# A change to a kernel

A Trainium2 kernel in raw Bass. Each change is traced through the code before it is run; then its result is given, and at the end why.

## The inputs

From the reference program:

~~~python
kernel_name = 'mk_prb_d1_jaxref_r8_a4b6ab'
~~~

The reference program's inputs, by name, type and shape:

~~~text
L0_attn_hidden_states: float32 [4, 256, 256]
L0_attn_w_qkv: float32 [256, 8192]
L0_attn_w_z: float32 [256, 4096]
L0_attn_w_b: float32 [256, 32]
L0_attn_w_a: float32 [256, 32]
L0_attn_w_out: float32 [4096, 256]
L0_attn_conv_w: float32 [8192, 4]
L0_attn_dt_bias: float32 [32]
L0_attn_A_log: float32 [32]
L0_attn_norm_weight: float32 [128]
L0_ffn_router_w: float32 [256, 8]
L0_ffn_w1: float32 [8, 256, 1024]
L0_ffn_w2: float32 [8, 512, 256]
L0_ffn_w_gate: float32 [256, 1024]
L0_ffn_w_up: float32 [256, 1024]
L0_ffn_w_down: float32 [1024, 256]
~~~

## The kernel

This version passes the check below. Parts that the changes do not touch are left out, as marked.

~~~python
from contextlib import ExitStack
import concourse.bass as bass
from concourse import mybir
F32 = mybir.dt.float32
F32R = mybir.dt.float32r
I32 = mybir.dt.int32
U32 = mybir.dt.uint32
ALU = mybir.AluOpType
ACT = mybir.ActivationFunctionType
P = 128
B, S, D = 4, 256, 256
T = B * S
NT = T // P
KD = D // P
HK, HV = 16, 32
REP = HV // HK
E, F = 8, 512
ES = 1024 // F
# ... lines 19 to 30 left out
def at_least(eng, sem, per_group, group, count):
    value = group * per_group + count
    if isinstance(value, int) and value <= 0:
# ... lines 34 to 37 left out
def build(nc, x, w_heads, w_out, w_b, w_a, dt_bias, A_log, norm_w, router_w, w_up, w_down, out):
    n_dram = nc.dram_tensor("n_scratch", (4, REP * B * 3, C32, C32), F32).ap()
    r_dram = nc.dram_tensor("r_scratch", (4, 2 * REP * B, C32, C32), F32).ap()
    eg_dram = nc.dram_tensor("eg_scratch", (HK, REP * B * EC), F32).ap()
    with ExitStack() as ctx:
        def sb(name, shape, dt=F32, where=ctx):
            return where.enter_context(nc.sbuf_tensor(name, shape, dt))
        def sem(name, where=ctx):
            return where.enter_context(nc.semaphore(name))
        passed = sem("waits_passed")
        acc = sb("acc", [P, NT, D])
        xhi = sb("xhi", [P, KD, T], F32R)
        xlo = sb("xlo", [P, KD, T], F32R)
        start = sb("start", [P, EC])
        ident = start[:, 0:P]
# ... lines 53 to 58 stand in the diff
        taps = [sb("taps0", [P, 2 + REP, KS])]
        head_w_in = sem("head_weights_in")
        head_w_hi = sem("head_hi_made")
        head_w_lo = sem("head_lo_made")
        NB = 2 * T // P + E - 1
        xs_dram = nc.dram_tensor("xs_scratch", (NB * P, D), F32).ap()
        ys_dram = nc.dram_tensor("ys_scratch", (NB * P, D), F32).ap()
        with ExitStack() as c2:
            w1a = sb("w1a", [P, E, KD, 2 * F], F32, c2)
            w2a = sb("w2a", [P, E, FJ, D], F32, c2)
            w2s = sb("w2s", [P, ES, FJ, D], F32, c2)
            w1hi = sb("w1hi", [P, KD, 2 * F], F32R, c2)
            w1lo = sb("w1lo", [P, KD, 2 * F], F32R, c2)
            hid = sb("hid", [P, FJ, T], F32, c2)
            sg = [sb(f"sg{i}", [P, 512], F32, c2) for i in range(2)]
            xn = sb("xn", [P, NT, D], F32, c2)
# ... lines 75 to 81 left out
            nega = sb("nega", [P, 1], F32, c2)
            nw = sb("nw", [P, 1], F32, c2)
            st = sb("st", [P, NT, 6], F32, c2)
            mv = sb("mv", [P, NT, 2], F32, c2)
            rstd = sb("rstd", [P, NT], F32, c2)
            earlier = sb("earlier", [P, P], F32, c2)
            every = sb("every", [P, P], F32, c2)
            iota_i = sb("iota_i", [P, NB], I32, c2)
            iota_f = sb("iota_f", [P, NB], F32, c2)
            full = sb("full", [P, E], F32, c2)
            within = sb("within", [P, E, NT], F32, c2)
            lg = sb("lg", [P, NT, E], F32, c2)
            top = sb("top", [P, NT, 8], F32, c2)
# ... lines 95 to 101 stand in the diff
            upto = sb("upto", [P, E, NT], F32, c2)
            over = sb("over", [P, E, E], F32, c2)
            nblk = sb("nblk", [P, E], F32, c2)
# ... lines 105 to 111 stand in the diff
            xT = hid[:, 0:KD, :]
            xsT = [sb(f"xsT{i}", [P, KD, P], F32, c2) for i in range(2)]
# ... lines 114 to 120 stand in the diff
            px = [c2.enter_context(nc.psum_tensor(f"px{i}", [P, 512], F32)) for i in range(2)]
            pT = [bank[:] for bank in pg + pu]
            pL = pd[0][:, 0:NT * (E + HV)].rearrange("p (t e) -> p t e", e=E + HV)
            pA = px[0][:, 0:S]
            pR = px[1]
            x_in = sem("x_in", c2)
            small_in = sem("small_in", c2)
            blank = sem("blank_rows_out", c2)
            shared_in = [sem(f"shared_weights_in{i}", c2) for i in range(ES)]
            expert_in = sem("expert_weights_in", c2)
            dve = sem("setup_dve_done", c2)
            act = sem("setup_act_done", c2)
            pool = sem("setup_pool_done", c2)
# ... lines 134 to 141 left out
            w_lo = sem("shared_lo_made", c2)
            g_full = sem("gate_full", c2)
            u_full = sem("up_full", c2)
            silu_done = sem("silu_done", c2)
            h_made = sem("hidden_made", c2)
            d_full = sem("down_full", c2)
            d_added = sem("down_added", c2)
            scattered = sem("rows_scattered", c2)
            xs_in = [sem(f"block_rows_in{i}", c2) for i in range(NT)]
            xt_full = sem("block_turned", c2)
            xt_made = sem("block_turned_made", c2)
            ht_full = sem("block_hidden_turned", c2)
            ht_made = sem("block_hidden_made", c2)
# ... lines 155 to 162 stand in the diff
            SHARED = [(s, j, half) for s in range(ES) for half in range(2) for j in range(FJ)]
            NS = len(SHARED)
            ROUTED = 16 + 2 * NT
            N_ABS, N_SP = 2, 17
            with nc.Block() as block:
                @block.sync
                def _(sp):
                    sp.dma_start(xn[:], x.rearrange("b (h p) d -> p (b h) d", p=P)).then_inc(x_in, 16)
                    for s in range(ES):
                        sp.dma_start(w1a[:, E - ES + s], w_up[E + s]).then_inc(shared_in[s], 16)
                        sp.dma_start(w2s[:, s], w_down[E + s]).then_inc(shared_in[s], 16)
                        if s == 0:
                            sp.dma_start(wrb[:, :, 0:E], router_w.rearrange("(k p) e -> p k e", p=P)).then_inc(small_in, 16)
# ... lines 176 to 182 left out
                    for e in range(E - ES):
                        sp.dma_start(w1a[:, e], w_up[e]).then_inc(expert_in, 16)
                        sp.dma_start(w2a[:, e], w_down[e]).then_inc(expert_in, 16)
                        if e == 1:
                            sp.wait_ge(pool, 6)
                            for h in range(D // P):
                                sp.dma_start(xs_dram.rearrange("(j p) d -> p j d", p=P)[:, :, h * P:(h + 1) * P],
                                             start[:, P:S].unsqueeze(1).to_broadcast([P, NB, P])).then_inc(blank, 16)
                    for s in range(ES):
# ... lines 192 to 195 left out
                        sp.dma_start(w1a[:, e], w_up[e]).then_inc(expert_in, 16)
# ... lines 197 to 201 left out
                    sp.wait_ge(decay_act, 4)
                    for b in range(B):
                        sp.dma_start(eg_dram.rearrange("g (r b n) -> b (g r) n", r=REP, b=B)[b],
                                     egx[b * HV:(b + 1) * HV]).then_inc(eg_out, 16)
                    for j in range(NB):
                        if j + NT < NB:
                            sp.wait_ge(xt_full, j + 1)
                            sp.dma_start(xn[:, j % NT, :], xs_dram[(j + NT) * P:(j + NT + 1) * P]).then_inc(xs_in[j % NT], 16)
                        if j >= 4:
                            sp.wait_ge(y_made, j - 3)
                            sp.dma_start(ys_dram[(j - 4) * P:(j - 3) * P], yb[j % 2]).then_inc(ys_out[j % 2], 16)
                    for j in range(NB - 4, NB):
# ... lines 214 to 219 stand in the diff
                    gp.memset(ones[:], 1.0).then_inc(pool, 1)
                    gp.memset(every[:], 1.0).then_inc(pool, 1)
                    gp.iota(iota_i[:], pattern=[[1, NB]], base=0, channel_multiplier=0).then_inc(pool, 1)
                    gp.wait_ge(pool, 1)
                    for tile in (start[:, 0:P], start[:, S:EC]):
                        gp.affine_select(out=tile, in_=tile, compare_op=ALU.not_equal, fill=1.0, base=0,
                                         pattern=[[-1, P]], channel_multiplier=1).then_inc(pool, 1)
                    gp.wait_ge(pool, 3)
                    gp.affine_select(out=earlier[:], in_=every[:], compare_op=ALU.is_gt, fill=0.0, base=0,
                                     pattern=[[1, P]], channel_multiplier=-1).then_inc(pool, 1)
                    gp.memset(full[:], 1.0).then_inc(pool, 1)
                    gp.memset(within[:], 1.0).then_inc(pool, 1)
# ... lines 232 to 234 left out
                    gp.tensor_copy(acc[:], xn[:]).then_inc(acc_in, 1)
                    def split(s):
                        gp.wait_ge(w_hi, s + 1)
                        if s:
                            gp.wait_ge(u_full, s * NS // ES)
                        gp.tensor_tensor(w1lo[:], w1a[:, E - ES + s], w1hi[:].bitcast(F32), ALU.subtract).then_inc(w_lo, 1)
                    split(0)
                    gp.wait_ge(blank, 16 * (D // P))
                    gp.wait_ge(route, ROUTED)
                    for i in range(2 * NT):
                        gp.indirect_dma_start(out=xs_dram, out_offset=bass.IndirectOffsetOnAxis(ap=posi[:, i:i + 1], axis=0),
                                              in_=xn[:, i % NT, :], in_offset=None).then_inc(scattered, 16)
                    split(1)
                    gp.wait_ge(head_w_in, 16)
                    gp.tensor_copy(taps[0][:], wraw[:, KD * NBLK * P:].rearrange("p (c k) -> p c k", k=KS)).then_inc(head_w_lo, 1)
# ... lines 250 to 260 stand in the diff
                        a.wait_ge(shared_in[s], 32)
                        if s:
                            a.wait_ge(u_full, s * NS // ES)
                        a.copy(w1hi[:], w1a[:, E - ES + s]).then_inc(w_hi, 1)
                    a.wait_ge(dve, 2 * NT + 1)
                    a.activation(rstd[:], rstd[:], ACT.Sqrt).then_inc(act, 1)
                    hi(0)
                    for n in range(4):
                        a.wait_ge(pe, n + 1)
                        a.copy(xT[:, n // 2, (n % 2) * 512:(n % 2 + 1) * 512], pT[n]).then_inc(act, 1)
                    for n in range(4):
                        a.copy(xhi[:, n // 2, (n % 2) * 512:(n % 2 + 1) * 512], pT[n]).then_inc(act, 1)
                    a.wait_ge(pe, 5)
# ... lines 274 to 276 left out
                    for n, (s, j, half) in enumerate(SHARED):
# ... lines 278 to 283 left out
                        if n == 2:
                            a.wait_ge(route, 2 * NT + 3)
                            a.activation(s12[:, 0, :], gap[:], ACT.Sigmoid).then_inc(act, 1)
                            a.activation(s12[:, 1, :], gap[:], ACT.Sigmoid, scale=-1.0).then_inc(act, 1)
# ... lines 288 to 303 left out
                    for j in range(NB):
# ... lines 305 to 309 left out
                    turned(NB - 1)
                @block.vector
                def _(v):
# ... lines 313 to 317 left out
                    def choose():
# ... lines 319 to 331 left out
                        step(v.tensor_tensor(either[:], chosen[:, 0], chosen[:, 1], ALU.add))
                    def locate():
                        v.wait_ge(counted, 1)
                        step(v.tensor_copy(tiles[:], pR[:, NT * E:2 * NT * E].rearrange("p (t e) -> p e t", e=E)))
                        step(v.tensor_tensor_scan(upto[:].rearrange("p e t -> p (e t)"), within[:].rearrange("p e t -> p (e t)"),
                                                  tiles[:].rearrange("p e t -> p (e t)"), 0.0, ALU.mult, ALU.add))
                        step(v.scalar_tensor_tensor(out=over[:], in0=iota_f[:, 0:E].unsqueeze(1).to_broadcast([P, E, E]),
                                                    scalar=float(P), in1=upto[:, :, NT - 1:NT].to_broadcast([P, E, E]),
                                                    op0=ALU.mult, op1=ALU.is_lt))
                        step(v.tensor_reduce(nblk[:], over[:], mybir.AxisListType.X, ALU.add))
                        step(v.tensor_tensor_scan(blkend[:], full[:], nblk[:], 0.0, ALU.mult, ALU.add))
                        v.tensor_tensor(upto[:], upto[:], tiles[:], ALU.subtract)
                        v.tensor_tensor(past[:], iota_f[:].unsqueeze(2).to_broadcast([P, NB, E]),
                                        blkend[:].unsqueeze(1).to_broadcast([P, NB, E]), ALU.is_ge)
                        step(v.tensor_tensor(nblk[:], blkend[:], nblk[:], ALU.subtract))
                        v.tensor_reduce(bexpf[:], past[:], mybir.AxisListType.X, ALU.add)
                        step(v.tensor_tensor(place[:], pR[:, 0:NT * E].rearrange("p (t e) -> p t e", e=E),
                                             upto[:].rearrange("p e t -> p t e"), ALU.add))
                        step(v.scalar_tensor_tensor(out=place[:], in0=nblk[:].unsqueeze(1).to_broadcast([P, NT, E]),
                                                    scalar=float(P), in1=place[:], op0=ALU.mult, op1=ALU.add))
                        step(v.tensor_tensor(chosen[:], chosen[:],
                                             place[:].rearrange("p t e -> p (t e)").unsqueeze(1).to_broadcast([P, 2, NT * E]), ALU.mult))
                        v.tensor_scalar(bexp[:], bexpf[:], float(E - 1), None, ALU.min)
                        step(v.tensor_reduce(posf[:], chosen[:].rearrange("p r (t e) -> p (r t) e", e=E),
                                             mybir.AxisListType.X, ALU.add))
                        step(v.tensor_copy(posi[:], posf[:]))
# ... lines 358 to 363 left out
                    def softplus(part):
                        if part == 0:
                            v.wait_ge(pe, 6)
                            soften(v.tensor_scalar(y, pA, dtb[:], None, ALU.add))
                            soften(v.scalar_tensor_tensor(out=u, in0=y, scalar=-1.0, in1=y, op0=ALU.mult, op1=ALU.max))
                        elif part == 1:
                            v.wait_ge(decay_act, 2)
                            soften(v.tensor_scalar(z2, u, 2.0, None, ALU.add))
                            soften(v.reciprocal(ratio[:], z2))
                            soften(v.tensor_tensor(ratio[:], ratio[:], u, ALU.mult))
                            soften(v.tensor_tensor(z2, ratio[:], ratio[:], ALU.mult))
                            soften(v.tensor_scalar(pp, z2, 1.0 / LOG1P, None, ALU.mult))
                        elif part == 2:
                            for odd in range(LOG1P - 2, 1, -2):
                                soften(v.scalar_tensor_tensor(out=pp, in0=pp, scalar=1.0 / odd, in1=z2,
                                                              op0=ALU.add, op1=ALU.mult))
                        elif part == 3:
                            soften(v.scalar_tensor_tensor(out=pp, in0=pp, scalar=1.0, in1=ratio[:], op0=ALU.add, op1=ALU.mult))
                            soften(v.tensor_scalar(pp, pp, 2.0, None, ALU.mult))
                            soften(v.scalar_tensor_tensor(out=pp, in0=y, scalar=0.0, in1=pp, op0=ALU.max, op1=ALU.add))
                            soften(v.tensor_scalar(nega[:], nega[:], -1.0, None, ALU.mult))
# ... lines 385 to 388 left out
                    def add(n):
                        v.wait_ge(d_full, n + 1)
                        if n == 0:
                            v.wait_ge(acc_in, 1)
                        if n >= NT // 2:
                            v.wait_ge(d_added, n - NT // 2 + 1)
                        t = 2 * n % NT
                        v.tensor_tensor(acc[:, t:t + 2, :].rearrange("p t d -> p (t d)"), pd[n % 2][:],
                                        acc[:, t:t + 2, :].rearrange("p t d -> p (t d)"), ALU.add).then_inc(d_added, 1)
# ... lines 398 to 404 left out
                    v.tensor_scalar(rstd[:], mv[:, :, 1], EPS_LN, None, ALU.add).then_inc(dve, 1)
# ... lines 406 to 409 left out
                    for t in range(NT):
                        ins = v.tensor_scalar(xn[:, t, :], xn[:, t, :], mv[:, t, 0:1], rstd[:, t:t + 1],
                                              ALU.subtract, ALU.mult)
# ... lines 413 to 422 left out
                    choose()
                    v.tensor_scalar(nwneg[:], nw[:], -1.0, None, ALU.mult).then_inc(dve, 1)
                    for n, (s, j, half) in enumerate(SHARED):
                        v.wait_ge(u_full, n + 1)
                        v.wait_ge(silu_done, n + 1)
                        if half == 0 and j == 0 and s:
                            v.wait_ge(d_full, 2)
                        if half == 1 and j == 0 and s:
                            v.wait_ge(d_full, 4)
                        v.tensor_tensor(hid[:, j, half * 512:(half + 1) * 512], pu[n % 2][:], sg[n % 2][:], ALU.mult).then_inc(h_made, 1)
                        if n == 0:
                            locate()
# ... lines 435 to 446 stand in the diff
                        v.wait_ge(xt_full, j + 1)
                        if j > 1:
                            v.wait_ge(u_full, NS + j - 1)
                        v.tensor_copy(xsT[j % 2][:], px[0][:, 0:D].rearrange("p (k t) -> p k t", k=KD)).then_inc(xt_made, 1)
                    def result(j):
                        v.wait_ge(y_full, j + 1)
                        if j > 1:
                            v.wait_ge(ys_out[j % 2], 16 * (j // 2))
                        v.tensor_copy(yb[j % 2], px[1][:, 0:D]).then_inc(y_made, 1)
                    turned(0)
                    turned(1)
                    add(6)
                    add(7)
                    v.wait_ge(eg_out, 16 * B)
                    for j in range(NB):
                        v.wait_ge(u_full, NS + j + 1)
                        v.wait_ge(silu_done, NS + j + 1)
                        if j > 1:
                            v.wait_ge(ht_full, j - 1)
                        v.tensor_tensor(hb[j % 2], pu[j % 2][:], sg[j % 2][:], ALU.mult).then_inc(h_made, 1)
                        if j + 2 < NB:
                            turned(j + 2)
                        if j >= 2:
# ... lines 470 to 484 stand in the diff
                    te.wait_ge(dve, DVE_XN)
                    for n in range(4):
                        for t in range(4):
                            ins = te.transpose(pT[n][:, t * P:(t + 1) * P],
                                               xn[:, (n % 2) * 4 + t, (n // 2) * P:(n // 2 + 1) * P], ident)
                        ins.then_inc(pe, 1)
                    te.wait_ge(small_in, 12 * 16)
                    te.wait_ge(act, ACT_XT)
                    for t in range(NT):
                        for k in range(KD):
                            ins = te.matmul(pL[:, t, :], xT[:, k, t * P:(t + 1) * P], wrb[:, k, :],
                                            start=(k == 0), stop=(k == KD - 1))
# ... lines 497 to 502 left out
                    te.wait_ge(act, ACT_XHI)
                    te.wait_ge(dve, N_LO)
                    def up(n):
                        s, j, half = SHARED[n]
                        cols = slice(half * 512, (half + 1) * 512)
                        if n % (NS // ES) == 0:
                            te.wait_ge(w_hi, s + 1)
                            te.wait_ge(w_lo, s + 1)
                        for bank, f0, made, released in ((pg, 0, g_full, silu_done), (pu, F, u_full, h_made)):
                            if n > 1:
                                te.wait_ge(released, n - 1)
                            for k in range(KD):
                                w = (slice(None), k, slice(f0 + j * P, f0 + (j + 1) * P))
                                te.matmul(bank[n % 2][:], w1hi[w], xhi[:, k, cols], start=(k == 0), stop=False)
                                te.matmul(bank[n % 2][:], w1hi[w], xlo[:, k, cols], start=False, stop=False)
                                ins = te.matmul(bank[n % 2][:], w1lo[w], xhi[:, k, cols], start=False, stop=(k == KD - 1))
                            ins.then_inc(made, 1)
                    def down(n):
                        s, half = n // (NT // 2), n % (NT // 2) // 2
                        if n == 0:
                            te.wait_ge(act, ACT_XHI + 1)
                            te.wait_ge(route, 1)
                        te.wait_ge(h_made, s * NS // ES + (half + 1) * FJ)
                        if n > 1:
                            te.wait_ge(d_added, n - 1)
                        for i in range(2):
                            t = 2 * n % NT + i
                            for j in range(FJ):
                                ins = te.matmul(pd[n % 2][:, i * D:(i + 1) * D], hid[:, j, t * P:(t + 1) * P], w2s[:, s, j, :],
                                                start=(j == 0), stop=(j == FJ - 1))
                        ins.then_inc(d_full, 1)
# ... lines 534 to 542 left out
                    def block_up(j, e):
                        te.wait_ge(xt_made, j + 1)
                        for bank, f0, made, released in ((pg, 0, g_full, silu_done), (pu, F, u_full, h_made)):
                            te.wait_ge(released, NS + j - 1)
                            for k in range(KD):
                                ins = te.matmul(bank[j % 2][:], xsT[j % 2][:, k, :],
                                                w1a[:, bass.ds(e, 1), k, f0:f0 + F].rearrange("p o f -> p (o f)"),
# ... lines 550 to 560 left out
                    def block_down(j, e):
                        te.wait_ge(ht_made, j + 1)
                        if j:
                            te.wait_ge(y_made, j)
                        else:
                            te.wait_ge(route, ROUTED)
                        for i in range(FJ):
                            ins = te.matmul(px[1][:, 0:D], hbT[j % 2][:, i * P:(i + 1) * P],
                                            w2a[:, bass.ds(e, 1), i, :].rearrange("p o d -> p (o d)"),
                                            start=(i == 0), stop=(i == FJ - 1))
                        ins.then_inc(y_full, 1)
                    up(0)
                    up(1)
                    te.wait_ge(route, 2 * NT + 5)
                    te.matmul(pR[:, 0:NT * E], earlier[:], either[:], start=True, stop=True)
# ... lines 576 to 588 stand in the diff
                    turn_rows(0)
                    turn_rows(1)
                    down(6)
                    down(7)
                    te.wait_ge(expert_in, 16 * 2 * E)
                    own = {}
                    for j in range(NB + 2):
                        if j < NB:
                            own[j] = te.value_load(bexp[0:1, j:j + 1], min_val=0, max_val=E - 1)
                            block_up(j, own[j])
                        if 1 <= j <= NB:
                            turn_hidden(j - 1)
                        if j + 2 < NB:
# ... lines 602 to 604 left out
        with ExitStack() as c3:
# ... lines 606 to 608 left out
            wo = sb("wo", [P, REP, D], F32, c3)
# ... lines 610 to 613 left out
            gated = sb("gated", [P, REP, T], F32, c3)
# ... lines 615 to 619 left out
            rk2 = sb("rk2", [P, NT], F32, c3)
            wneg = sb("wneg", [P, NT, REP], F32, c3)
            ssk = sb("ssk", [P, NT], F32, c3)
            nm = [sb(f"nm{i}", [P, BH, 2, EC], F32, c3) for i in range(2)]
            halves = [sb(f"halves{i}", [P, NM * C64], F32, c3) for i in range(2)]
            rb = halves[0][C64:P].rearrange("p (i c) -> p i c", c=C32)
            p2 = halves[0][0:C64].rearrange("p (m t) -> p m t", t=C64)
            prod = halves[1][C64:P, 0:256]
            t64 = halves[1][0:C64].rearrange("p (m t) -> p m t", t=C64)
            rf = sb("rf", [P, NM, P], F32, c3)
            an = sb("an", [P, NM, P], F32, c3)
            zz = an
            tc2 = sb("tc2", [P, NM, C32], F32, c3)
# ... lines 633 to 638 stand in the diff
            ra = [c3.enter_context(nc.psum_tensor(f"ra{i}", [P, 512], F32)) for i in range(2)]
            rv = [c3.enter_context(nc.psum_tensor(f"rv{i}", [P, 512], F32)) for i in range(2)]
            wo_in = sem("w_out_in", c3)
            eg_in = sem("decays_in", c3)
            pj_full = sem("proj_full", c3)
            tap_made = sem("first_tap_made", c3)
            conv_step = sem("conv_step", c3)
            silu_made = sem("kqv_made", c3)
            z_made = sem("z_made", c3)
            sq_made = sem("kq_squares_made", c3)
            small = sem("key_scales", c3)
            sk_made = sem("key_norms_made", c3)
            kk_full = sem("kk_full", c3)
# ... lines 652 to 656 left out
            elim = sem("elimination_step", c3)
# ... lines 658 to 670 left out
            ORDER = ("K0 P4 P5 SA TR0 K1 SO P6 OUT0 OUT1 K2 TR1 TR2 TR3 P7 OUT2 P8 OUT3 P9 P10 OUT4 P11 LA1 K3 LA2 P0 P1 "
                     "LB1_0 LB1_1 LB2_0 LB2_1 OUT5 U1_0 OUT6 U1_1 OUT7 SQ N21_0 N21_1 U2_0 U2_1 P2 O0 VT0 O1 P3 VT1 O2 O3 "
                     "VT2 VT3").split()
            ORDER_A = ("P4 P5 TR0 S4 P6 W SO TR1 TR2 S5 P7 P8 TR3 P9 SQ S6 P10 LA1 P11 LA2 P0 LB1_0 LB1_1 S7 LB2_0 LB2_1 P1 "
                       "U1_0 SK U1_1 S0 U2_0 U2_1 P2 VT0 O0 S1 O1 P3 VT1 O2 O3 VT2 VT3 S2 S3").split()
            ORDER_V = ("K0 P4 K1 SO P5 P6 OUT0 OUT1 P7 OUT2 K2 LA1 K3 P0 OUT3 OUT4 OUT5 OUT6 OUT7 SQ N21_0 N21_1 P1 P2 O0 O1 "
# ... lines 677 to 681 left out
            EARLY = {"W", "P0", "P1", "P2", "P3", "S0", "S1", "S2", "S3"}
# ... lines 683 to 687 left out
            class Iteration:
                def __init__(self, b, odd, order, early=True, front=True, back=True, tail=True):
# ... lines 690 to 699 left out
                    counted = isinstance(b, int)
# ... lines 701 to 712 left out
                def a_before(self, item):
                    if isinstance(self.b, int) and self.b <= 0:
                        return AFIRST if self.b == 0 and kind(item) in FRONT else 0
                    return AFIRST + APER * (self.b - 1) + FULL_A[item] + 1
                def v_before(self, item):
                    if isinstance(self.b, int) and self.b <= 0:
# ... lines 719 to 746 left out
            def _(sp):
                def load_weights(n):
# ... lines 749 to 751 left out
                    sp.dma_start(wraw[:], w_heads[bass.ds(n, 1)].rearrange("o p f -> p (o f)")).then_inc(head_w_in, 16)
                def load_decays(n):
                    at_least(sp, nm_made, 16, n, 0)
                    sp.dma_start(eg[:].rearrange("p r b s -> p (r b s)"),
                                 eg_dram[bass.ds(n, 1), :].rearrange("o n -> (o n)").partition_broadcast(P)).then_inc(eg_in, 16)
                def load_w_out(n, it):
                    sp.wait_ge(v_free, it.v("OUT7"))
                    apart(sp, passed)
                    sp.dma_start(wo[:], w_out[bass.ds(n, 1)].rearrange("o p r d -> p (o r) d")).then_inc(wo_in, 16)
# ... lines 761 to 773 left out
                def blocks_back(n, it):
                    if isinstance(n, int) and n == 0:
# ... lines 776 to 789 left out
                def run(it):
# ... lines 791 to 801 left out
                    if "OUT7" in it.vpos and "O3" not in it.vpos:
                        out_v = out.rearrange("b (h p) d -> p (b h) d", p=P)
                        for t in range(0, NT, 4):
                            sp.wait_ge(v_free, it.v(f"OUT{t + 3}"))
                            sp.dma_start(out_v[:, t:t + 4, :], acc[:, t:t + 4, :]).then_inc(out_sem, 16)
# ... lines 807 to 809 left out
            def _(gp):
# ... lines 811 to 820 left out
                def eliminate(n, it):
# ... lines 822 to 825 left out
                    gp.memset(rb.rearrange("p i c -> p (i c)")[:, 0:C32 * C32:C32 + 1], 1.0).then_inc(elim, 1)
                    count = 1
                    for t in range(C32 - 2, 0, -1):
                        w = C32 - 1 - t
                        tmp = prod[:, 0:t * w].rearrange("p (i c) -> p i c", c=w)
                        gp.wait_ge(elim, n * NELIM + count)
                        gp.tensor_tensor(tmp, rb[:, 0:t, t:t + 1].to_broadcast([4 * NM, t, w]),
                                         rb[:, t:t + 1, t + 1:].to_broadcast([4 * NM, t, w]), ALU.mult).then_inc(elim, 1)
                        gp.wait_ge(elim, n * NELIM + count + 1)
                        gp.tensor_tensor(rb[:, 0:t, t + 1:], rb[:, 0:t, t + 1:], tmp, ALU.add).then_inc(elim, 1)
                        count += 2
                gp.memset(rf[:], 0.0).then_inc(init, 1)
                gp.memset(t64, 0.0).then_inc(init, 1)
# ... lines 839 to 844 stand in the diff
                    if "K3" in it.items:
                        eliminate(it.b + 1, it)
                iterations(gp, run, ["W", "K3"])
            @block.scalar
            def _(a):
                def split_hi(n, par):
                    a.wait_ge(head_w_in, 16 * n + 16)
                    at_least(a, pj_full, 12, n, -12)
                    a.copy(whi[par][:], wraw[:, 0:KD * NBLK * P].rearrange("p (k f) -> p k f", k=KD)).then_inc(head_w_hi, 1)
                def tap(n, par, j):
                    a.wait_ge(pj_full, 12 * n + j + 1)
                    if j == 0:
                        a.wait_ge(head_w_lo, 2 * n + 1)
# ... lines 858 to 876 left out
                def run(it):
                    b, odd, items = it.b, it.odd, it.items
                    n, par = b + 1, 1 - odd
                    for item in items:
# ... lines 881 to 886 left out
                                gate(n, par, it, j)
                            else:
                                tap(*group(it, j), j)
                        elif k == "S":
                            silu(group(it, number(item))[0], it, number(item))
                        elif item == "SQ":
                            a.wait_ge(silu_made, 8 * n + 4)
                            if "SO" in it.vpos:
                                a.wait_ge(v_full, it.v("SO"))
                            a.activation(sq[:, 0:B, :], kq[:, :, 1, :], ACT.Square).then_inc(sq_made, 1)
                        elif item == "SK":
                            a.wait_ge(small, 16 * n + 14)
                            at_least(a, a_free, 1, it.a_before("VT3"), 0)
# ... lines 900 to 905 stand in the diff
                            a.wait_ge(a_full, it.a(item))
                            bank = it.abank[item]
                            a.copy(p1[0:C32].rearrange("p m t -> p (m t)"), bank[0:C32, :])
                            a.copy(p1[C64:C64 + C32].rearrange("p m t -> p (m t)"), bank[C64:C64 + C32, :]).then_inc(a_free, 1)
                        elif item == "LA2":
                            a.wait_ge(a_full, it.a(item))
                            bank = it.abank[item][:].rearrange("p (m t) -> p m t", t=C32)
                            a.copy(rf[0:C32, :, C32:C64], bank[0:C32])
                            a.copy(t64[C32:C64, :, 0:C32], bank[C32:C64])
                            a.copy(rf[C64:C64 + C32, :, C64 + C32:P], bank[C64:C64 + C32]).then_inc(a_free, 1)
                        elif k == "LB2":
                            i = number(item)
                            a.wait_ge(a_full, it.a(item))
# ... lines 919 to 924 left out
                        elif k in ("U1", "U2"):
                            i, c = number(item), int(k == "U2")
                            a.wait_ge(a_full, it.a(item))
                            a.copy(zz[:, c * BH + 4 * i:c * BH + 4 * i + 4, :], it.abank[item][:].rearrange("p (m t) -> p m t", t=P)).then_inc(a_free, 1)
# ... lines 929 to 948 left out
            def _(v):
                def convolve(n, par, j):
                    v.wait_ge(tap_made, 8 * n + j + 1)
                    for s in range(1, KS):
# ... lines 953 to 955 left out
                        v.scalar_tensor_tensor(out=y, in0=pj[j % 2][:, :, 0:S - s],
                                               scalar=taps[par][:, piece(j)[0], KS - 1 - s:KS - s], in1=y,
                                               op0=ALU.mult, op1=ALU.add).then_inc(conv_step, 1)
                def decays(n, par, b_):
# ... lines 960 to 962 left out
                    for r in range(REP):
                        decay = eg[:, r, b_, :]
                        v.tensor_tensor_scan(decay, decay, start[:], 0.0, ALU.mult, ALU.add).then_inc(decay_made, 1)
                    v.wait_ge(kk_full, B * n + b_ + 1)
                    for c, bank in ((0, pk1), (1, pk2)):
                        t = 2 * b_ + c
                        v.tensor_tensor_reduce(out=nm[par][:, REP * b_, 0, c * P:(c + 1) * P], in0=bank[:, 0, 0:P], in1=ident,
                                               scale=1.0, scalar=EPS_L2, op0=ALU.mult, op1=ALU.add,
                                               accum_out=sk[:, t:t + 1]).then_inc(small, 1)
                    two = slice(2 * b_, 2 * b_ + 2)
                    v.wait_ge(small, count + 2)
                    v.reciprocal(rk2[:, two], sk[:, two]).then_inc(small, 1)
                    v.wait_ge(small, count + 3)
                    v.scalar_tensor_tensor(out=wneg[:, two], in0=beta[:, bass.ds(n, 1), two, :].rearrange("p o t r -> p (o t) r"),
                                           scalar=-1.0, in1=rk2[:, two].unsqueeze(2).to_broadcast([P, 2, REP]),
                                           op0=ALU.mult, op1=ALU.mult).then_inc(small, 1)
                    v.wait_ge(small, count + 4)
                    for r in range(REP):
                        v.wait_ge(decay_made, 2 * B * n + 2 * b_ + r + 1)
                        bh = b_ * REP + r
                        for c, bank, lo, hi in ((0, pk1, 0, S), (1, pk2, S, EC)):
                            w = hi - lo
# ... lines 985 to 990 stand in the diff
                    if not isinstance(b, int) or b >= 0:
# ... lines 992 to 997 stand in the diff
                            v.wait_ge(v_full, it.v(item))
                            v.tensor_scalar(sqe[par][:], it.vbank[item][:, 0:NT], EPS_L2, EPS_RMS * P,
                                            ALU.add, ALU.mult).then_inc(v_free, 1)
                        elif k == "K":
                            decays(n, par, number(item))
                        elif item == "LA1":
                            v.wait_ge(back_in, 64 * b + 64)
                            v.transpose(t64[0:C32, :, 0:C32], rf[0:C32, :, 0:C32]).then_inc(tt_made, 1)
                            v.transpose(t64[C32:C64, :, C32:C64], rf[C32:C64, :, C32:C64]).then_inc(tt_made, 1)
                            v.transpose(tc2[C64:C64 + C32], rf[C64:C64 + C32, :, C64:C64 + C32]).then_inc(tt_made, 1)
                        elif k == "N21":
                            i = number(item)
                            v.wait_ge(v_full, it.v(item))
                            part = vn[:, BH + 4 * i:BH + 4 * i + 4, :]
                            v.tensor_tensor(part, it.vbank[item][:].rearrange("p (m t) -> p m t", t=P), part, ALU.add).then_inc(v_free, 1)
                        elif k == "O":
# ... lines 1014 to 1019 left out
                            v.scalar_tensor_tensor(out=gated[:, :, i * S:(i + 1) * S],
                                                   in0=it.vbank[item][:].rearrange("p (r s) -> p r s", r=2),
                                                   scalar=nwneg[:, 0:1], in1=zs[odd][:, :, i * S:(i + 1) * S],
                                                   op0=ALU.mult, op1=ALU.mult).then_inc(v_free, 1)
                        elif item == "SO":
                            v.wait_ge(v_full, it.v(item))
                            v.scalar_tensor_tensor(out=f2[:], in0=it.vbank[item][:, 0:NT * REP].rearrange("p (t r) -> p t r", r=REP),
                                                   scalar=1.0 / P, in1=sqe[par][:].unsqueeze(2).to_broadcast([P, NT, REP]),
                                                   op0=ALU.mult, op1=ALU.add).then_inc(v_free, 1)
                        elif k == "OUT":
# ... lines 1030 to 1036 left out
                            v.scalar_tensor_tensor(out=acc[:, t, :], in0=bank[:, 0:D], scalar=fr[:, t, 0:1], in1=acc[:, t, :],
                                                   op0=ALU.mult, op1=ALU.add).then_inc(acc_step, 1)
                            v.wait_ge(acc_step, NT * (b - 1) + t + 1)
                            v.scalar_tensor_tensor(out=acc[:, t, :], in0=bank[:, D:2 * D], scalar=fr[:, t, 1:2], in1=acc[:, t, :],
                                                   op0=ALU.mult, op1=ALU.add).then_inc(v_free, 1)
                iterations(v, run, ORDER_V)
            @block.tensor
            def _(te):
# ... lines 1045 to 1072 left out
                def run(it):
                    b, odd, items = it.b, it.odd, it.items
                    n, par = b + 1, 1 - odd
                    for item in items:
# ... lines 1077 to 1109 left out
                        elif item == "LA1":
                            if isinstance(b, int) and b == 0:
# ... lines 1112 to 1158 left out
                        elif k == "N21":
# ... lines 1160 to 1162 left out
                            for q in range(4):
                                s = 4 * i + q
                                ins = te.matmul(bank[:, q * P:(q + 1) * P], nm[odd][:, s, 0, P:S], zz[:, s, :], start=True, stop=True)
                            ins.then_inc(v_full, 1)
                        elif k == "O":
# ... lines 1168 to 1170 left out
                            for r in range(REP):
                                s = i * REP + r
                                te.matmul(bank[:, r * S:(r + 1) * S], zz[:, s, :], nm[odd][:, s, 1, 0:S], start=True, stop=False)
                                ins = te.matmul(bank[:, r * S + P:(r + 1) * S], zz[:, BH + s, :], nm[odd][:, s, 1, S:EC],
# ... lines 1175 to 1185 left out
                        elif k == "OUT":
# ... lines 1187 to 1189 left out
                            for r in range(REP):
                                ins = te.matmul(bank[:, r * D:(r + 1) * D], gated[:, r, t * P:(t + 1) * P], wo[:, r, :],
# ... lines 1192 to 1194 left out
def kernel(L0_attn_hidden_states, L0_attn_w_qkv, L0_attn_w_z, L0_attn_w_b, L0_attn_w_a, L0_attn_w_out, L0_attn_conv_w,
# ... lines 1196 to 1206 left out
    w = np.concatenate([blocks(wqkv, HK, 1), blocks(wqkv, 0, 1), blocks(wqkv, 2 * HK, REP), blocks(L0_attn_w_z, 0, REP)], axis=3)
    c = np.concatenate([conv_blocks(cw, HK, 1), conv_blocks(cw, 0, 1), conv_blocks(cw, 2 * HK, REP)], axis=2)
    w_heads = np.concatenate([w.reshape(HK, P, -1), c.reshape(HK, P, -1)], axis=2)
    w_out = np.asarray(L0_attn_w_out).reshape(HK, REP, P, D).transpose(0, 2, 1, 3)
    gate = np.asarray(L0_ffn_w_gate).reshape(D, ES, F)
    up = np.asarray(L0_ffn_w_up).reshape(D, ES, F)
    shared = np.concatenate([gate, up], axis=2).transpose(1, 0, 2)
    w_up = np.concatenate([np.asarray(L0_ffn_w1), shared]).reshape(EA, KD, P, 2 * F).transpose(0, 2, 1, 3)
    w_down = np.concatenate([np.asarray(L0_ffn_w2), np.asarray(L0_ffn_w_down).reshape(ES, F, D)])
    w_down = w_down.reshape(EA, FJ, P, D).transpose(0, 2, 1, 3)
# ... lines 1217 to 1225 left out
    out = nc.dram_tensor("out", (B, S, D), F32, kind="ExternalOutput").ap()
# ... lines 1227 to 1229 left out
~~~

## The check

Each version is built for the chip and then run in the instruction-level simulator with its race detector on. The run must end, and the outputs must be finite and agree with the reference within bounds. A version can fail by a data race, a semaphore race, a deadlock, NaN or inf, wrong values, a read of memory that it has not written, or a refusal by the build. The simulator fills memory that was never written with NaN and refuses most reads of bytes that still belong to an earlier tile.

## Change 1, to the kernel above

~~~diff
--- before.py
+++ after.py
@@ -53,6 +53,10 @@
         ones = sb("ones", [P, 1])
         beta = sb("beta", [P, HK, NT, REP])
         nwneg = sb("nwneg", [P, 1])
+        s12 = sb("s12", [P, 2, NT])
+        posi = sb("posi", [P, 2 * NT], U32)
+        gathered = sem("rows_gathered")
+        mixed = sem("rows_added")
         wraw = sb("wraw", [P, KD * NBLK * P + (2 + REP) * KS])
         whi = [sb("whi0", [P, KD, NBLK * P], F32R)]
         wlo = [sb("wlo0", [P, KD, NBLK * P], F32R)]
@@ -95,7 +99,6 @@
             topi = sb("topi", [P, NT, 8], U32, c2)
             topf = sb("topf", [P, NT, 8], F32, c2)
             gap = sb("gap", [P, NT], F32, c2)
-            s12 = sb("s12", [P, 2, NT], F32, c2)
             chosen = sb("chosen", [P, 2, NT * E], F32, c2)
             either = sb("either", [P, NT * E], F32, c2)
             tiles = sb("tiles", [P, E, NT], F32, c2)
@@ -105,7 +108,6 @@
             blkend = sb("blkend", [P, E], F32, c2)
             place = sb("place", [P, NT, E], F32, c2)
             posf = sb("posf", [P, 2 * NT], F32, c2)
-            posi = sb("posi", [P, 2 * NT], U32, c2)
             past = sb("past", [P, NB, E], F32, c2)
             bexpf = sb("bexpf", [P, NB], F32, c2)
             bexp = sb("bexp", [P, NB], I32, c2)
@@ -114,7 +116,6 @@
             hb = [soft[:, 2 * i:2 * i + 2, :].rearrange("p a s -> p (a s)") for i in range(2)]
             hbT = [w2s[:, 0, 2 * i:2 * i + 2, :].rearrange("p a d -> p (a d)") for i in range(2)]
             yb = [hid[:, 0, i * D:(i + 1) * D] for i in range(2)]
-            yg = w1a[:, 0:2].rearrange("p e k f -> p (e k f)").rearrange("p (i d) -> p i d", d=D)
             pg = [c2.enter_context(nc.psum_tensor(f"pg{i}", [P, 512], F32)) for i in range(2)]
             pu = [c2.enter_context(nc.psum_tensor(f"pu{i}", [P, 512], F32)) for i in range(2)]
             pd = [c2.enter_context(nc.psum_tensor(f"pd{i}", [P, 512], F32)) for i in range(2)]
@@ -155,8 +156,6 @@
             y_full = sem("block_out_full", c2)
             y_made = sem("block_out_made", c2)
             ys_out = [sem(f"block_out_written{i}", c2) for i in range(2)]
-            gathered = sem("rows_gathered", c2)
-            mixed = sem("rows_added", c2)
             DVE_XN, ACT_STD = 2 * NT + 4, 1
             ACT_XT, ACT_XHI = ACT_STD + 4, ACT_STD + 8
             N_LO = DVE_XN + 4
@@ -214,6 +213,8 @@
                         sp.wait_ge(y_made, j + 1)
                         sp.dma_start(ys_dram[j * P:(j + 1) * P], yb[j % 2]).then_inc(ys_out[j % 2], 16)
                     sp.wait_ge(eg_out, 16 * B)
+                    for i in range(2):
+                        sp.wait_ge(ys_out[i], 16 * ((NB + 1 - i) // 2))
                 @block.gpsimd
                 def _(gp):
                     gp.memset(start[:], 0.0).then_inc(pool, 1)
@@ -250,11 +251,6 @@
                     gp.wait_ge(head_w_hi, 1)
                     gp.tensor_tensor(wlo[0][:], wraw[:, 0:KD * NBLK * P].rearrange("p (k f) -> p k f", k=KD),
                                      whi[0][:].bitcast(F32), ALU.subtract).then_inc(head_w_lo, 1)
-                    for i in range(2):
-                        gp.wait_ge(ys_out[i], 16 * ((NB + 1 - i) // 2))
-                    for i in range(2 * NT):
-                        gp.indirect_dma_start(out=yg[:, i, :], out_offset=None, in_=ys_dram,
-                                              in_offset=bass.IndirectOffsetOnAxis(ap=posi[:, i:i + 1], axis=0)).then_inc(gathered, 16)
                 @block.scalar
                 def _(a):
                     def hi(s):
@@ -435,12 +431,9 @@
                             assert count[0] == ROUTED, count
                         elif n in (2, 5, 7, 9, 11):
                             softplus((2, 5, 7, 9, 11).index(n))
-                        if n == 9:
-                            add(0)
-                            add(1)
-                        elif n == 13:
-                            add(2)
-                            add(3)
+                        if n == 7:
+                            for m in range(4):
+                                add(m)
                     add(4)
                     add(5)
                     def turned(j):
@@ -470,15 +463,6 @@
                             result(j - 2)
                     result(NB - 2)
                     result(NB - 1)
-                    v.wait_ge(act, ACT_XHI + 3)
-                    for i in range(2 * NT):
-                        v.wait_ge(gathered, 2 * NT * 16)
-                        t = i % NT
-                        if i >= NT:
-                            v.wait_ge(mixed, i - NT + 1)
-                        v.scalar_tensor_tensor(out=acc[:, t, :], in0=yg[:, i, :], scalar=s12[:, i // NT, t:t + 1],
-                                               in1=acc[:, t, :], op0=ALU.mult, op1=ALU.add).then_inc(mixed, 1)
-                    v.wait_ge(mixed, 2 * NT)
                 @block.tensor
                 def _(te):
                     te.wait_ge(pool, 6)
@@ -576,13 +560,9 @@
                     te.matmul(pR[:, NT * E:2 * NT * E], every[:], either[:], start=True, stop=True).then_inc(counted, 1)
                     for n in range(2, 8):
                         up(n)
-                    down(0)
-                    down(1)
-                    for n in range(8, 12):
-                        up(n)
-                    down(2)
-                    down(3)
-                    for n in range(12, 16):
+                    for n in range(4):
+                        down(n)
+                    for n in range(8, 16):
                         up(n)
                     down(4)
                     down(5)
@@ -633,6 +613,8 @@
             p1 = sb("p1", [P, NM, C32], F32, c3)
             f2 = sb("f2", [P, NT, REP], F32, c3)
             fr = sb("fr", [P, NT, REP], F32, c3)
+            yg = [zz[:].rearrange("p m t -> p (m t)")[:, i * D:(i + 1) * D] for i in range(NT)]
+            yg += [gated[:].rearrange("p r t -> p (r t)")[:, i * D:(i + 1) * D] for i in range(NT)]
             pj = [c3.enter_context(nc.psum_tensor(f"pj{i}", [P, 2, S], F32)) for i in range(2)]
             pk1 = c3.enter_context(nc.psum_tensor("pk1", [P, 2, S], F32))
             pk2 = c3.enter_context(nc.psum_tensor("pk2", [P, 2, P], F32))
@@ -839,6 +821,9 @@
                 gp.wait_ge(init, 2)
                 gp.memset(prod, 0.0).then_inc(init, 1)
                 gp.wait_ge(init, 3)
+                for i in range(2 * NT):
+                    gp.indirect_dma_start(out=yg[i], out_offset=None, in_=ys_dram,
+                                          in_offset=bass.IndirectOffsetOnAxis(ap=posi[:, i:i + 1], axis=0)).then_inc(gathered, 16)
                 def run(it):
                     if "W" in it.items:
                         split_lo(it.b + 2, it.odd)
@@ -900,6 +885,8 @@
                             a.activation(ssk[:], sk[:], ACT.Sqrt).then_inc(sk_made, 1)
                         elif k == "TR":
                             i = number(item)
+                            if isinstance(b, int) and b == 0 and i == 0:
+                                a.wait_ge(mixed, 2 * NT)
                             a.wait_ge(a_full, it.a(item))
                             a.copy(an[:, 4 * i:4 * i + 4, :].rearrange("p m t -> p (m t)"), it.abank[item][:]).then_inc(a_free, 1)
                         elif item == "LA1":
@@ -985,6 +972,15 @@
                             v.scalar_tensor_tensor(out=nm[par][:, bh, :, lo:hi], in0=bank[:], scalar=wneg[:, 2 * b_ + c, r:r + 1],
                                                    in1=eg[:, r, b_, lo:hi].unsqueeze(1).to_broadcast([P, 2, w]),
                                                    op0=ALU.mult, op1=ALU.mult).then_inc(nm_made, 1)
+                def combine():
+                    v.wait_ge(gathered, 2 * NT * 16)
+                    for i in range(2 * NT):
+                        t = i % NT
+                        if i >= NT:
+                            v.wait_ge(mixed, i - NT + 1)
+                        v.scalar_tensor_tensor(out=acc[:, t, :], in0=yg[i], scalar=s12[:, i // NT, t:t + 1],
+                                               in1=acc[:, t, :], op0=ALU.mult, op1=ALU.add).then_inc(mixed, 1)
+                    v.wait_ge(mixed, 2 * NT)
                 def run(it):
                     b, odd, items = it.b, it.odd, it.items
                     n, par = b + 1, 1 - odd
@@ -992,6 +988,8 @@
                         v.wait_ge(v_free, it.vbase)
                     for item in items:
                         k = kind(item)
+                        if item == "P0" and isinstance(b, int) and b == -1:
+                            combine()
                         if k == "P" and not is_gate(number(item)):
                             convolve(*group(it, number(item)), number(item))
                         elif item == "SQ":
~~~

### Trace

1. The diff, in order.
- `s12` (F32 [P,2,NT]) and `posi` (U32 [P,2*NT]) move from `c2` to the outer scope, and so do semaphores `gathered` and `mixed`.
- The `yg` alias on `w1a` goes.
- `sp` gains waits on `ys_out[0]` and `ys_out[1]` at the end of the first block.
- Pool loses those waits and the 16 gathers.
- Vector runs `add(0..3)` at n=7 instead of pairs at n=9 and n=13.
- Vector loses the combine tail, including `v.wait_ge(act, ACT_XHI + 3)`.
- TensorE runs `down(0..3)` after `up(7)`, then `up(8..15)`.
- A new `yg` lies on `zz` (which is `an`) and on `gated`.
- Pool gathers before its `iterations` call in the second block.
- ScalarE waits `mixed` before TR0 of b=0.
- Vector gets `combine()`, called before P0 of b=-1.

2. Shapes. T=1024, NT=8, REP=2, E=8, ES=2, FJ=4, and NS=2·2·4=16. NB=2·8+7=23. TR writes `an[:, 4 * i:4 * i + 4, :]` from a 512-column bank for TR0..TR3, so `an` has at least 16×128=2048 floats per partition. The first eight `yg` slices need 8·256=2048 and fit. `gated` is [P,2,1024], also 2048 floats, and takes the other eight. Each slice is [P,256], matching a row of `ys_dram`. SBUF grows by 64+64 bytes in the second scope only; the first scope merely moves them.

3. Can the new MLP order deadlock? SHARED is s, half, j, so n=0..3 is half 0, n=4..7 is half 1, and n=8 begins s=1.
- `down(0)` and `down(1)` need `h_made` ≥ 4; `down(2)` and `down(3)` need `h_made` ≥ 8.
- Vector increments `h_made` to 8 at n=7, before reaching the loop of `add(m)`.
- `down(1)` has n>1 false and runs at once; `add(0)` needs `d_full` 1. `down(2)` needs `d_added` 1, given by `add(0)`; `add(2)` needs `d_full` 3; `down(3)` needs `d_added` 2.
- The two engines alternate, each waiting on something the other has already reached.
- `softplus(2)` at n=7 holds only `soften` steps on `pp`, with no foreign wait printed in that branch.

This closes: the pair ends at `d_full`=4, `d_added`=4.

4. Does `up(8)` then proceed? It waits `w_hi` and `w_lo` ≥ 2. The second `a.copy(w1hi[:]...)` waits `u_full` ≥ 8, and `split(1)` waits the same count; both were met by `up(7)`. `split(1)` also stands after `gp.wait_ge(route, ROUTED)`. ROUTED is asserted in the branch printed before `elif n in (2, 5, 7, 9, 11)`. `locate()` itself runs at n=0. The new block at n=7 needs only `acc_in` ≥ 1, from Pool's copy ahead of `split(0)`, and `down(0..3)`, whose own waits are `act` ≥ ACT_XHI+1, `route` ≥ 1, `h_made` and `d_added`; none needs `split(1)`. Buffers for `up(8)` need `silu_done` and `h_made` ≥ 7, present. No cycle appears.

5. Are `hid` and `pd` protected? At n=8 Vector overwrites half 0 of `hid` after `v.wait_ge(d_full, 2)`, and at n=12 half 1 after `d_full` ≥ 4; both are already 4. `down(4)` writes `pd[0]` after `d_added` ≥ 3, meaning `add(2)`, the last reader of that bank, is done; `down(5)` waits 4 for `add(3)`. `pL` shares `pd[0]`, and `down(0)` keeps its `act` and `route` waits. TensorE writes and Vector reads of one bank are ordered by these counts, as the Trainium skill page "PSUM — Partial Sum Buffer" demands. `add(4)` touches acc tiles 0 and 1 again after `d_added` ≥ 1. Each accumulation region also closes its j loop before the next begins, so no partial sum stays open.

6. Are all rows in `ys_dram` before a gather reads them? Blocks j go out on `ys_out[j % 2]`: 12 even and 11 odd. The new `sp` waits are 16·12=192 and 16·11=176, the exact totals. The skill's DMA page says only the full increment means landed data; these are full. The `sp` waits end its part of the first block, and the gathers sit in the second section. The join between the sections is what lets `c3` reuse `c2` memory under Pool's `gp.memset(rf[:], 0.0)`; the exact lines opening that section are left out. On that join, `posi` from Vector and `s12` from ScalarE are also ordered, which replaces the removed `act` wait. Both names now outlive `c2`, so their bytes cannot be overlaid by `c3`.

7. Does the removal of the Vector tail leave `acc` unordered? `add(6)` and `add(7)` precede the whole routed loop, then the section boundary, then `combine()`. OUT updates `acc` later on Vector, and `combine()` ends with `v.wait_ge(mixed, 2 * NT)`. For i=8 the wait is `mixed` ≥ 1, which covers the i=0 update of tile 0; for i=15 it is ≥ 8, covering i=7. `mixed` has one incrementing engine. `gathered` receives 16·16=256 and is waited only at 256, so a partial mix of completions cannot satisfy it.

8. Who else touches the `yg` bytes while gathers and `combine()` use them?
- `an`: ScalarE's TR copies. In ORDER_A TR0 precedes TR1, TR2 and TR3, and at b=0 it waits `mixed` ≥ 16. U1 and U2 copies into `zz` stand after them on the same engine.
- `gated`: written by Vector's O items, whose `gated` update comes after `combine()` in Vector's queue and behind its final wait.
- TensorE reads `zz` in N21 and O, and `gated` in OUT; those products belong to later items.
- Printed Pool memsets of the second block hit `rf`, `t64`, `prod` and `rb`, on `rf` and `halves`, not these tensors.

Could TR run at b=-1, before the guard? `par` is `1 - odd` for the group being built while back items read `nm[odd]`, so a b=-1 TR would have no group to turn. The item filter, though, is left out.

9. Does `combine()` run exactly once, early enough? It needs P0 among Vector's items at integer b=-1. EARLY holds P0, and `split_lo(it.b + 2, ...)` shows EARLY work serves group b+2, so b=-1 prepares group 1's P0. The first iterations are integers: the existing code tests `b == 0` and `b >= 0`. The iteration list itself is left out. Were P0 absent, TR0 would hang; nothing printed suggests that.

10. Can the waits loop? Pool's gathers precede its `run` and follow only its own `init` counts, so `gathered` arrives without Vector or ScalarE. Vector at P0 of b=-1 has passed K3 in ORDER_V and needs ScalarE only for earlier items. ScalarE blocks at TR0 of b=0, later than what `combine()` needs. At b=-1, `eliminate` on Pool comes after the gathers and depends on nothing from TR0. The graph is acyclic as far as it is printed.

11. Operand legality. The combine instruction takes two SBUF tensors starting at partition 0 and a [P,1] scalar from `s12`. The gather uses the same U32 index column and SBUF destination shape as the removed one, issued from Pool, where the skill places indirect DMA.

12. Weighing. No fault was found. The riskiest new access is the gather into `an` under ScalarE's TR copies, closed by `a.wait_ge(mixed, 2 * NT)` at TR0 of b=0. The left-out iteration list and section boundary keep a small doubt, with a hang at that wait or a race on the overlay as the alternatives. The forecast is a pass.

Verdict before the run: it passes the check (chance of passing: 86 in 100).

### Result

The version failed with a data race.

~~~text
RaceCondition: Serialization hazard (Pool instruction with Q7 core 4 reading SBUF partitions 64-79 then Pool instruction with Q7 core 0 reading SBUF partitions 64-79): the earlier instruction completes at semaphore $101 >= 256 and engine Pool has only waited for $101 >= 0 when the current instruction issues; two Q7 cores both reading, or both writing, the same 16 SBUF partitions at the same time can corrupt data and hang the Pool engine (seen on trn2 hardware). Make the Pool engine wait for the earlier instruction's completion before it issues the current one.
Earlier instruction:
I-3482 :  PL DMACopy out=[dt.float32@gated_set+1792:[[2048, 128], [1, 256]]] in=[dt.float32@ys_scratch_set:[[256, 2944], [1, 256]], dt.uint32@posi_set+15:[[16, 128], [1, 1]], R[Pool_last_index_3480]] queue=qPoolDynamic mode=Copy oob_is_err=True cce_op=AluOpType.bypass single_packet=False ant_dge_precooked=False  update:S[rows_gathered]+=16
Current instruction:
I-3493 :  PL TensorTensor wait:S[elimination_step]>=1 out=[dt.float32@halves1_set+65536:[[1024, 64], [1, 30]]] in=[dt.float32@halves0_set+65566:[[1024, 64], [32, 30]], dt.float32@halves0_set+66527:[[1024, 64], [0, 30], [1, 1]]] op=AluOpType.mult  update:S[elimination_step]++1
~~~

## Trying a fix

The earlier instruction, I-3482, is the last of the 16 new gathers: it reads `posi` column 15 and completes at `gathered` 16·16 = 256, which Pool never awaits. There Q7 core 4 reads partitions 64-79. The current one, I-3493, is the first `gp.tensor_tensor` of `eliminate`: t=30, w=1, on `rb`, which starts at partition 64, so core 0 reads partitions 64-79. Its wait is `elim` ≥ 1, from the memset, and says nothing about a gather. The change set this off by moving the gathers in front of `eliminate`; Vector's wait in `combine()` does not hold Pool. Pool itself must wait for 256. Directly behind the gather loop, one wait covers all 16 gathers and every later `eliminate`. The printed first-block Pool compute after the scatters starts at partition 0, where the cores match.

~~~diff
--- before.py
+++ after.py
@@ -825,4 +825,5 @@
                     gp.indirect_dma_start(out=yg[i], out_offset=None, in_=ys_dram,
                                           in_offset=bass.IndirectOffsetOnAxis(ap=posi[:, i:i + 1], axis=0)).then_inc(gathered, 16)
+                gp.wait_ge(gathered, 2 * NT * 16)
                 def run(it):
                     if "W" in it.items:
~~~

Pool now passes 2·8·16 = 256 before any `eliminate`, which is the exact count the message names. The gathers follow only `init` ≥ 3 and the first block, so the wait depends on no later work of another engine and closes no cycle. It adds no semaphore and no bytes. The remaining risk is a second fault that this race hid, such as an overlay hazard on `an` or `gated`, or the left-out iteration list; it looks small. Chance of passing: 88 in 100.

The patched version passed the check.

The pass confirms that Pool's own wait at the full count clears the reported fault, and that the run ends with correct outputs; the patched version was not run on a chip. The patch cures the fault and keeps the whole change. It gives up any overlap of the gathers with later Pool work, including the start of `eliminate` and any `split_lo` ahead of it. A wait at the head of the first `eliminate` would likely keep the latter overlap; no run tested that.

## Why change 1 failed

The rule comes from the message: two Q7 cores may not both read, or both write, the same 16 SBUF partitions at once, so Pool itself has to wait for the earlier instruction before it issues the later. Before the change, the gathers closed Pool's printed work in the first block, and that block's end and the second block's setup stood between them and `eliminate`. The hazard is real on trn2, with possible corruption or a Pool hang, though this kernel was not run on a chip.

The trace in hindsight. Step 10 holds for deadlock but stopped short: "`eliminate` on Pool comes after the gathers and depends on nothing from TR0." It never asked whether the gathers were complete when `eliminate` issued. Step 8 asked who touches the `yg` bytes, but not what Pool reads: the `posi` column is a Pool operand as well. For the gather, step 11 looked at the dtype of that column, the destination shape and the issuing engine, but not at which Q7 core reads which partitions of the column. Step 12 found no fault and left the gathers' overlap with later Pool instructions out of its alternatives.

The printed code showed it: `rb` and `prod` start at `C64`, the index operand at partition 0, and no `gp.wait_ge(gathered, ...)` follows. The Trainium skill's page "GPSIMD Engine Reference" warns that consecutive Pool instructions are not a barrier between Q7 cores, with a read after another core's write as its case; the message reports the read-read form. In the kernel before the change, Vector's tail also waited for `gathered` at its full count before the first block ended, though how the block's end passes that on to Pool is not printed.

To carry over. When indirect DMAs are moved to stand before Pool compute, count the Q7 cores of each Pool compute instruction from the start partition of its operand. Where, with no block's end between, a core other than the one that serves the DMA's index operand would read the same 16 partitions, or where two different cores would both write the same 16, Pool itself must first have a wait from which the DMA's full completion follows, or an explicit drain, even if both only read.
